# Issuing the next batch's node-feature load one batch earlier on the sync queue of the two-layer graph kernel

A Trainium2 kernel in raw Bass, reviewed for correctness before it was run.

## The reference

~~~python
import numpy as np
import jax
import jax.numpy as jnp
def _softmax(x, axis=-1):
    return jax.nn.softmax(x, axis=axis)
def _gelu(x):
    return jax.nn.gelu(x, approximate=True)
def _silu(x):
    return jax.nn.silu(x)
def _sigmoid(x):
    return jax.nn.sigmoid(x)
def _layernorm(x, axis=-1, eps=1e-05):
    m = jnp.mean(x, axis=axis, keepdims=True)
    v = jnp.var(x, axis=axis, keepdims=True)
    return (x - m) / jnp.sqrt(v + eps)
def _scatter_add(tgt, idx, src, axis=0):
    return tgt.at[idx].add(src)
def _segment_sum(src, seg, n):
    return jax.ops.segment_sum(src, seg, n)
kernel_name = 'mk_adj_resnorm_d2_adj_r2_e969e7'
def setup_inputs(seed: int=0):
    np.random.seed(seed)
    _w = jnp.asarray
    def _rec_inputs():
        import jax
        import jax.numpy as jnp
        _gk = jax.random.key(seed)
        x = -0.0002928 + 1 * jax.random.normal(jax.random.fold_in(_gk, 1), (8, 1024, 128), jnp.float32)
        _w = (1.0 + jnp.arange(1024, dtype=jnp.float32)) ** (-0.5)
        _w = _w / _w.mean()
        _pij = jnp.clip(0.00195312 * _w[:, None] * _w[None, :], 0.0, 1.0)
        _a = jax.random.uniform(jax.random.fold_in(_gk, 2), (8, 1024, 1024)) < _pij
        _af = _a.astype(jnp.float32)
        adj = _af
        return (x, adj)
    x, adj = _rec_inputs()
    def _L0_gnn_setup():
        import jax, jax.numpy as jnp
        import numpy as np
        H = 128
        EPS_RENORM = 1e-10
        EPS_LN = 1e-12
        key = jax.random.key(seed)
        ks = jax.random.split(key, 10)
        B, N = (8, 1024)
        hidden_state = jax.random.normal(ks[0], (B, N, H), dtype=jnp.float32)
        adjacency_matrix = jax.random.randint(ks[1], (B, N, N), 0, 2).astype(jnp.float32)
        def lin(kw, kb):
            W = jax.random.normal(kw, (H, H), dtype=jnp.float32) * (2.0 / (H + H)) ** 0.5
            bound = 1.0 / np.sqrt(H)
            b = jax.random.uniform(kb, (H,), minval=-bound, maxval=bound, dtype=jnp.float32)
            return (W, b)
        Wl, bl = lin(ks[2], ks[3])
        Ws, bs = lin(ks[4], ks[5])
        Wr, br = lin(ks[6], ks[7])
        ln_w = jnp.ones((H,), dtype=jnp.float32)
        ln_b = jnp.zeros((H,), dtype=jnp.float32)
        return {'hidden_state': hidden_state, 'adjacency_matrix': adjacency_matrix, 'Wl': Wl, 'bl': bl, 'Ws': Ws, 'bs': bs, 'Wr': Wr, 'br': br, 'ln_w': ln_w, 'ln_b': ln_b}
    _L0_gnn_all = _L0_gnn_setup()
    _L0_gnn_in = {k: v for k, v in _L0_gnn_all.items() if k in ('Wl', 'bl', 'Ws', 'bs', 'Wr', 'br', 'ln_w', 'ln_b')}
    del _L0_gnn_all
    def _L1_gnn_setup():
        import jax, jax.numpy as jnp
        import numpy as np
        B, N, C_IN, C_OUT = (8, 1024, 128, 128)
        key = jax.random.key(seed)
        k1, k2, k3 = jax.random.split(key, 3)
        x = jax.random.normal(k1, (B, N, C_IN), dtype=jnp.float32)
        adj = jax.random.uniform(k2, (B, N, N), dtype=jnp.float32)
        limit = float(np.sqrt(6.0 / (C_IN + C_OUT)))
        weight = jax.random.uniform(k3, (C_IN, C_OUT), minval=-limit, maxval=limit, dtype=jnp.float32)
        bias = jnp.zeros((C_OUT,), dtype=jnp.float32)
        return {'x': x, 'adj': adj, 'weight': weight, 'bias': bias}
    _L1_gnn_all = _L1_gnn_setup()
    _L1_gnn_in = {k: v for k, v in _L1_gnn_all.items() if k in ('weight', 'bias')}
    del _L1_gnn_all
    return {'x': x, 'adj': adj, 'L0_gnn_Wl': _L0_gnn_in['Wl'], 'L0_gnn_bl': _L0_gnn_in['bl'], 'L0_gnn_Ws': _L0_gnn_in['Ws'], 'L0_gnn_bs': _L0_gnn_in['bs'], 'L0_gnn_Wr': _L0_gnn_in['Wr'], 'L0_gnn_br': _L0_gnn_in['br'], 'L0_gnn_ln_w': _L0_gnn_in['ln_w'], 'L0_gnn_ln_b': _L0_gnn_in['ln_b'], 'L1_gnn_weight': _L1_gnn_in['weight'], 'L1_gnn_bias': _L1_gnn_in['bias']}
def reference(x, adj, L0_gnn_Wl, L0_gnn_bl, L0_gnn_Ws, L0_gnn_bs, L0_gnn_Wr, L0_gnn_br, L0_gnn_ln_w, L0_gnn_ln_b, L1_gnn_weight, L1_gnn_bias):
    import jax
    import jax.numpy as jnp
    def _L0_gnn_ref(hidden_state, adjacency_matrix, Wl, bl, Ws, bs, Wr, br, ln_w, ln_b):
        import jax, jax.numpy as jnp
        import numpy as np
        H = 128
        EPS_RENORM = 1e-10
        EPS_LN = 1e-12
        B, N, Hd = hidden_state.shape
        temper = Hd ** 0.5
        u = jnp.einsum('bnh,bmh->bnm', hidden_state, hidden_state) / temper
        scores = jax.nn.softmax(u, axis=-1)
        delta = scores * adjacency_matrix
        att = delta / (jnp.sum(delta, axis=2, keepdims=True) + EPS_RENORM)
        i = jnp.arange(N)[:, None]
        j = jnp.arange(N)[None, :]
        att_left = jnp.where(j > i, att, 0.0)
        att_self = jnp.where(j == i, att, 0.0)
        att_right = jnp.where(j < i, att, 0.0)
        h_left = hidden_state @ Wl.T + bl
        h_self = hidden_state @ Ws.T + bs
        h_right = hidden_state @ Wr.T + br
        ctx = jnp.einsum('bnm,bmh->bnh', att_left, h_left) + jnp.einsum('bnm,bmh->bnh', att_self, h_self) + jnp.einsum('bnm,bmh->bnh', att_right, h_right)
        mu = jnp.mean(ctx, axis=-1, keepdims=True)
        var = jnp.mean((ctx - mu) ** 2, axis=-1, keepdims=True)
        o = ln_w * ((ctx - mu) / jnp.sqrt(var + EPS_LN)) + ln_b
        return jax.nn.relu(o)
    def _L1_gnn_ref(x, adj, weight, bias):
        import jax, jax.numpy as jnp
        import numpy as np
        B, N, C_IN, C_OUT = (8, 1024, 128, 128)
        d_inv_sqrt = (jnp.sum(adj, axis=-1) + 1e-05) ** (-0.5)
        adj_norm = d_inv_sqrt[..., :, None] * adj * d_inv_sqrt[..., None, :]
        support = jnp.einsum('bni,io->bno', x, weight)
        return jnp.einsum('bnm,bmo->bno', adj_norm, support) + bias
    x = _layernorm(x + _L0_gnn_ref(x, adj, L0_gnn_Wl, L0_gnn_bl, L0_gnn_Ws, L0_gnn_bs, L0_gnn_Wr, L0_gnn_br, L0_gnn_ln_w, L0_gnn_ln_b), axis=-1)
    x = _layernorm(x + _L1_gnn_ref(x, adj, L1_gnn_weight, L1_gnn_bias), axis=-1)
    return x
_drawn_inputs = setup_inputs
def setup_inputs(seed=0):
    import zlib
    import numpy as np
    out = dict(_drawn_inputs(seed))
    spreads = {'L0_gnn_ln_w': (1.0, 0.2), 'L0_gnn_ln_b': (0.0, 0.1), 'L1_gnn_bias': (0.0, 0.1)}
    factors = {'L0_gnn_bl': 3.313, 'L0_gnn_bs': 8.0}
    for name, (base, spread) in spreads.items():
        noise = np.random.default_rng([zlib.crc32(name.encode()), seed]).standard_normal(out[name].shape)
        drawn = base * np.exp(spread * noise) if base else spread * noise
        out[name] = jnp.asarray(drawn.astype(out[name].dtype))
    for name, factor in factors.items():
        out[name] = (out[name] * factor).astype(out[name].dtype)
    return out
~~~

## The kernel before

This version passed the check below.

~~~python
from contextlib import ExitStack
import concourse.bass as bass
from concourse import mybir
F32 = mybir.dt.float32
F32R = mybir.dt.float32r
ALU = mybir.AluOpType
ACT = mybir.ActivationFunctionType
AX = mybir.AxisListType
P = 128
Q = 32
EPS_RENORM = 1e-10
EPS_CTX = 1e-12
EPS_LN = 1e-5
EPS_DEG = 1e-5
def wait(eng, sem, value):
    if value > 0:
        eng.wait_ge(sem, value)
def two_layer_graph_kernel(nc, x, adj, Wl, bl, Ws, bs, Wr, br, ln_w, ln_b, W1, b1, out):
    B, N, H = x.shape
    NB = N // P
    HB = NB // 2
    HALF = N // 2
    NQ = P // Q
    MOVES = 16 * NQ * NQ
    SHRINK = float(H) ** -0.25
    assert H == P and NB == 8 and HALF == 512
    with ExitStack() as ctx:
        def sb(name, shape, dt=F32):
            return ctx.enter_context(nc.sbuf_tensor(name, shape, dt))
        def pb(name, shape):
            return ctx.enter_context(nc.psum_tensor(name, shape, F32))
        def sem(name):
            return ctx.enter_context(nc.semaphore(name))
        parts = sb("parts", [P, 3, P])
        wraw = sb("wraw", [P, 3, H])
        wT_hi = sb("wT_hi", [P, 3 * H], F32R)
        wT_lo = sb("wT_lo", [P, 3 * H], F32R)
        bias_bc = sb("bias_bc", [P, 3 * H])
        w1_sb = sb("w1_sb", [P, H])
        lnw_bc = sb("lnw_bc", [P, H])
        lnb_bc = sb("lnb_bc", [P, H])
        b1_bc = sb("b1_bc", [P, H])
        x_rows = sb("x_rows", [P, 2, NB, H])
        xT_hi = sb("xT_hi", [P, N], F32R)
        xT_lo = sb("xT_lo", [P, N], F32R)
        h_sum = sb("h_sum", [P, 2, NB, 3 * H])
        a_rows = sb("a_rows", [P, NB, N])
        a_blk = sb("a_blk", [P, NB, NQ, NB, Q])
        aT = sb("aT", [P, NB, NQ, NB, Q])
        e_rows = sb("e_rows", [P, 2, N])
        d_rows = sb("d_rows", [P, 2, N])
        dT = sb("dT", [P, 2, NB, P])
        dM = sb("dM", [P, 2, 3, P])
        yT = sb("yT", [P, 2, HALF])
        c_rows = sb("c_rows", [P, 2, HB, H])
        x1p = sb("x1p", [P, NB, H])
        x1b = sb("x1b", [P, NB, H])
        fin = sb("fin", [P, 2, HB, H])
        junk = sb("junk", [P, N], mybir.dt.bfloat16)
        nmax = sb("nmax", [P, 2])
        zsum = sb("zsum", [P, NB])
        dsum = sb("dsum", [P, NB])
        deg = sb("deg", [P, NB])
        vdeg = sb("vdeg", [P, NB])
        dinv = sb("dinv", [P, NB])
        minus_half = sb("minus_half", [P, HB])
        rn = sb("rn", [P, 2, HB])
        floor = sb("floor", [P, 2, HB])
        NORMS = ("c", "x", "f")
        stats = {k: sb(f"stats_{k}", [P, 2, HB, 3]) for k in NORMS}
        nmean = {k: sb(f"nmean_{k}", [P, 2, HB]) for k in ("c", "x")}
        var = {k: sb(f"var_{k}", [P, 2, HB]) for k in NORMS}
        power = {k: sb(f"power_{k}", [P, 2, HB]) for k in NORMS}
        scale = {"c": power["c"], "x": sb("scale_x", [P, 2, HB])}
        shift = {k: sb(f"shift_{k}", [P, 2, HB]) for k in ("c", "x")}
        ps_u = pb("ps_u", [P, N])
        ps_d = pb("ps_d", [P, NB, P])
        ps_c = pb("ps_c", [P, 2, HALF])
        ps_y = pb("ps_y", [P, HALF])
        ps_m = pb("ps_m", [P, HALF])
        const_in = sem("const_in")
        bias_in = sem("bias_in")
        bcast_in = sem("bcast_in")
        w1_in = sem("w1_in")
        const_gp = sem("const_gp")
        const_t = sem("const_t")
        const_hi = sem("const_hi")
        const_ok = sem("const_ok")
        x_in = sem("x_in")
        a_in = [sem(f"a_in{i}") for i in range(NB)]
        xt_tr = sem("xt_tr")
        xt_hi = sem("xt_hi")
        xt_split = sem("xt_split")
        h_ready = sem("h_ready")
        h_added = sem("h_added")
        u_ready = sem("u_ready")
        nmax_ready = sem("nmax_ready")
        exp_done = sem("exp_done")
        d_ready = sem("d_ready")
        dt_tr = sem("dt_tr")
        dt_out = sem("dt_out")
        mask_done = sem("mask_done")
        ctx_done = sem("ctx_done")
        a_turned = sem("a_turned")
        a_moved = [sem(f"a_moved{g}") for g in range(2)]
        deg_done = sem("deg_done")
        deg_added = sem("deg_added")
        dinv_ready = sem("dinv_ready")
        c_sum = sem("c_sum")
        c_step = sem("c_step")
        c_var = sem("c_var")
        c_power = sem("c_power")
        c_scale = sem("c_scale")
        c_norm = sem("c_norm")
        affine_w = sem("affine_w")
        affine_b = sem("affine_b")
        x_step = sem("x_step")
        x_var = sem("x_var")
        x_power = sem("x_power")
        x_mul = sem("x_mul")
        x_scale = sem("x_scale")
        x1p_ready = sem("x1p_ready")
        x1b_mul = sem("x1b_mul")
        x1b_ready = sem("x1b_ready")
        y_done = sem("y_done")
        yT_ready = sem("yT_ready")
        o_ready = sem("o_ready")
        o_read = sem("o_read")
        f_step = sem("f_step")
        f_var = sem("f_var")
        f_power = sem("f_power")
        f_norm = sem("f_norm")
        fin_free = [sem(f"fin_free{h}") for h in range(2)]
        ident = parts[:, 2, :]
        def x_block_rows(t, b, r0, r1):
            v = t[bass.ds(b, 1), r0:r1, :]
            return v.rearrange("o (j p) h -> p (o j) h", p=P)
        def block_rows(t, b, i):
            return t[bass.ds(b, 1), i * P:(i + 1) * P, :].rearrange("o p m -> (o p) m")
        def blocks_of(half):
            return slice(HB * half, HB * (half + 1))
        def bc(t):
            return t[:, :].rearrange("p (a h) -> p a h", a=1).to_broadcast([P, HB, H])
        def y_bank(b, half):
            return ps_u[:, 0:HALF] if b == B - 1 and half else ps_y[:, :]
        def o_bank(b, half):
            return ps_d[:, 0:HB, :].rearrange("p j c -> p (j c)") if b == B - 1 and half else ps_m[:, :]
        def means(norm, half):
            return stats[norm][:, half, :, 1]
        def squares(norm, half):
            return stats[norm][:, half, :, 2]
        def affine_on(eng, b, half):
            n = 2 * b + half
            c = c_rows[:, half, :, :]
            eng.wait_ge(c_norm, n + 1)
            eng.tensor_tensor(c, c, bc(lnw_bc), ALU.mult).then_inc(affine_w, 1)
            eng.wait_ge(affine_w, n + 1)
            eng.tensor_tensor(c, c, bc(lnb_bc), ALU.add).then_inc(affine_b, 1)
        def norm_f_on(eng, b, half):
            n = 2 * b + half
            eng.wait_ge(f_power, n + 1)
            for k in range(HB):
                v = fin[:, half, k, :]
                last = eng.tensor_scalar(v, v, stats["f"][:, half, k, 1:2], power["f"][:, half, k:k + 1],
                                         ALU.subtract, ALU.mult)
            last.then_inc(f_norm, 1)
        block = ctx.enter_context(nc.Block())
        @block.sync
        def _(sp):
            def load_x(b):
                wait(sp, xt_tr, 2 * (b - 1))
                wait(sp, x_step, 4 * (b - 1))
                sp.dma_start(x_rows[:, b % 2, :, :], x_block_rows(x, b, 0, N)).then_inc(x_in, 16)
            def load_a(b, i):
                g = NB * b + i
                wait(sp, d_ready, g - NB + 1)
                wait(sp, a_turned, g - NB + 1)
                wait(sp, deg_done, g - NB + 1)
                sp.dma_start(a_rows[:, i, :], block_rows(adj, b, i)).then_inc(a_in[i], 16)
            def move_blocks(b, half):
                sp.wait_ge(a_turned, NB * b + HB * (half + 1))
                wait(sp, y_done, 2 * (b - 1) + half + 1)
                for q in range(NQ):
                    for m in range(NQ):
                        sp.dma_start(aT[m * Q:(m + 1) * Q, blocks_of(half), q, :, :],
                                     a_blk[q * Q:(q + 1) * Q, blocks_of(half), m, :, :])\
                          .then_inc(a_moved[half], 16)
            def load_weights():
                for k, w in enumerate((Wl, Wr, Ws)):
                    sp.dma_start(wraw[:, k, :], w).then_inc(const_in, 16)
            def load_biases():
                for k, v in enumerate((bl, br, bs)):
                    sp.dma_start(bias_bc[:, k * H:(k + 1) * H], v.partition_broadcast(P)).then_inc(bias_in, 16)
            def load_norm_constants():
                for t, v in ((lnw_bc, ln_w), (lnb_bc, ln_b), (b1_bc, b1)):
                    sp.dma_start(t[:, :], v.partition_broadcast(P)).then_inc(bcast_in, 16)
            def store(b, half):
                sp.wait_ge(f_norm, 2 * b + half + 1)
                sp.dma_start(x_block_rows(out, b, half * HALF, (half + 1) * HALF), fin[:, half, :, :])\
                  .then_inc(fin_free[half], 16)
            def first_batch(b):
                load_x(b)
                load_a(b, 0)
                load_weights()
                load_a(b, 1)
                load_biases()
                load_a(b, 2)
                load_norm_constants()
                load_a(b, 3)
                load_a(b, 4)
                load_a(b, 5)
                load_a(b, 6)
                move_blocks(b, 0)
            def batch(b, p):
                load_x(b)
                load_a(p, 7)
                load_a(b, 0)
                load_a(b, 1)
                load_a(b, 2)
                load_a(b, 3)
                load_a(b, 4)
                move_blocks(p, 1)
                load_a(b, 5)
                move_blocks(b, 0)
                load_a(b, 6)
                store(p, 0)
                store(p, 1)
            def last_batch(p):
                load_a(p, 7)
                move_blocks(p, 1)
                store(p, 0)
                store(p, 1)
            first_batch(0)
            for b in range(1, B):
                batch(b, b - 1)
            last_batch(B - 1)
        @block.tensor
        def _(pe):
            def split_matmul(o, hi_l, lo_l, hi_r, lo_r):
                pe.matmul(o, hi_l, hi_r, start=True, stop=False)
                pe.matmul(o, hi_l, lo_r, start=False, stop=False)
                return pe.matmul(o, lo_l, hi_r, start=False, stop=True)
            def m_read_x(b, k):
                pe.wait_ge(xt_split, 2 * b + k + 1)
            def m_read_h(b, j):
                pe.wait_ge(h_added, NB * b + j + 1)
            def m_read_o(b, half):
                wait(pe, o_read, 2 * b + half + 1)
            def turn_x(b, k):
                pe.wait_ge(x_in, 16 * (b + 1))
                for j in range(HB):
                    last = pe.transpose(ps_m[:, j * P:(j + 1) * P], x_rows[:, b % 2, HB * k + j, :], ident)
                last.then_inc(xt_tr, 1)
            def turn_weights():
                pe.wait_ge(const_in, 16 * 3)
                for k in range(3):
                    last = pe.transpose(ps_y[:, k * H:(k + 1) * H], wraw[:, k, :], ident)
                last.then_inc(const_t, 1)
            def scores(b, i):
                g = NB * b + i
                pe.wait_ge(xt_split, 2 * (b + 1))
                wait(pe, exp_done, g)
                s = slice(i * P, (i + 1) * P)
                for k in range(2):
                    c = slice(k * HALF, (k + 1) * HALF)
                    last = split_matmul(ps_u[:, c], xT_hi[:, s], xT_lo[:, s], xT_hi[:, c], xT_lo[:, c])
                last.then_inc(u_ready, 1)
            def project(b, j):
                pe.wait_ge(xt_split, 2 * b + j // HB + 1)
                if b == 0 and j == 0:
                    pe.wait_ge(const_ok, 1)
                s = slice(j * P, (j + 1) * P)
                split_matmul(ps_m[:, 0:3 * H], xT_hi[:, s], xT_lo[:, s], wT_hi[:, :], wT_lo[:, :])\
                    .then_inc(h_ready, 1)
            def turn_d(b, i):
                g = NB * b + i
                pe.wait_ge(d_ready, g + 1)
                wait(pe, dt_out, g)
                for j in range(NB):
                    last = pe.transpose(ps_d[:, j, :], d_rows[:, i % 2, j * P:(j + 1) * P], ident)
                last.then_inc(dt_tr, 1)
            def context_far(b, i):
                g, half = NB * b + i, i // HB
                pe.wait_ge(dt_out, g + 1)
                pe.wait_ge(h_added, NB * (b + 1))
                if i % HB == 0:
                    wait(pe, c_norm, 2 * (b - 1) + half + 1)
                o = ps_c[:, half, (i % HB) * P:(i % HB + 1) * P]
                for t, j in enumerate(j for j in range(NB) if j != i):
                    k = 0 if j > i else 1
                    pe.matmul(o, dT[:, i % 2, j, :], h_sum[:, b % 2, j, k * H:(k + 1) * H],
                              start=t == 0, stop=False)
            def context_near(b, i):
                g, half = NB * b + i, i // HB
                pe.wait_ge(mask_done, g + 1)
                o = ps_c[:, half, (i % HB) * P:(i % HB + 1) * P]
                for k in range(3):
                    last = pe.matmul(o, dM[:, i % 2, k, :], h_sum[:, b % 2, i, k * H:(k + 1) * H],
                                     start=False, stop=k == 2)
                last.then_inc(ctx_done, 1)
            def gather(b, half, j0, j1):
                pe.wait_ge(a_moved[half], MOVES * (b + 1))
                pe.wait_ge(x1p_ready, 2 * b + (j1 - 1) // HB + 1)
                if j0 == 0:
                    if b == B - 1 and half:
                        pe.wait_ge(exp_done, NB * B)
                    else:
                        wait(pe, yT_ready, 2 * b + half)
                for j in range(j0, j1):
                    last = pe.matmul(y_bank(b, half), x1p[:, j, :],
                                     aT[:, blocks_of(half), :, j, :].rearrange("p i q c -> p (i q) c"),
                                     start=j == 0, stop=j == NB - 1)
                if j1 == NB:
                    last.then_inc(y_done, 1)
            def second_product(b, half):
                pe.wait_ge(yT_ready, 2 * b + half + 1)
                pe.wait_ge(w1_in, 32)
                for j in range(HB):
                    last = pe.matmul(o_bank(b, half)[:, j * P:(j + 1) * P], yT[:, half, j * P:(j + 1) * P],
                                     w1_sb[:, :], start=True, stop=True)
                last.then_inc(o_ready, 1)
            def first_batch(b):
                turn_x(b, 0)
                m_read_x(b, 0)
                turn_x(b, 1)
                turn_weights()
                m_read_x(b, 1)
                project(b, 0)
                scores(b, 0)
                m_read_h(b, 0)
                project(b, 1)
                m_read_h(b, 1)
                project(b, 2)
                scores(b, 1)
                m_read_h(b, 2)
                project(b, 3)
                m_read_h(b, 3)
                project(b, 4)
                turn_d(b, 0)
                m_read_h(b, 4)
                project(b, 5)
                scores(b, 2)
                m_read_h(b, 5)
                project(b, 6)
                turn_d(b, 1)
                m_read_h(b, 6)
                project(b, 7)
                scores(b, 3)
                context_far(b, 0)
                context_near(b, 0)
                context_far(b, 1)
                turn_d(b, 2)
                scores(b, 4)
                context_near(b, 1)
                context_far(b, 2)
                turn_d(b, 3)
                scores(b, 5)
                context_near(b, 2)
                turn_d(b, 4)
                context_far(b, 3)
                scores(b, 6)
                context_near(b, 3)
                context_far(b, 4)
                turn_d(b, 5)
                scores(b, 7)
                context_near(b, 4)
            def batch(b, p):
                m_read_o(p - 1, 1)
                m_read_h(p, 7)
                turn_x(b, 0)
                context_far(p, 5)
                m_read_x(b, 0)
                turn_x(b, 1)
                turn_d(p, 6)
                context_near(p, 5)
                m_read_x(b, 1)
                project(b, 0)
                scores(b, 0)
                m_read_h(b, 0)
                project(b, 1)
                turn_d(p, 7)
                context_far(p, 6)
                m_read_h(b, 1)
                project(b, 2)
                context_near(p, 6)
                scores(b, 1)
                context_far(p, 7)
                m_read_h(b, 2)
                project(b, 3)
                context_near(p, 7)
                m_read_h(b, 3)
                project(b, 4)
                gather(p, 0, 0, 1)
                turn_d(b, 0)
                scores(b, 2)
                gather(p, 0, 1, 2)
                m_read_h(b, 4)
                project(b, 5)
                gather(p, 0, 2, 3)
                m_read_h(b, 5)
                project(b, 6)
                gather(p, 0, 3, 4)
                m_read_h(b, 6)
                project(b, 7)
                turn_d(b, 1)
                context_far(b, 0)
                context_near(b, 0)
                scores(b, 3)
                context_far(b, 1)
                turn_d(b, 2)
                context_near(b, 1)
                gather(p, 0, 4, 8)
                scores(b, 4)
                m_read_h(b, 7)
                second_product(p, 0)
                gather(p, 1, 0, 4)
                gather(p, 1, 4, 8)
                scores(b, 5)
                m_read_o(p, 0)
                second_product(p, 1)
                turn_d(b, 3)
                context_far(b, 2)
                context_near(b, 2)
                turn_d(b, 4)
                scores(b, 6)
                context_far(b, 3)
                context_near(b, 3)
                context_far(b, 4)
                turn_d(b, 5)
                scores(b, 7)
                context_near(b, 4)
            def last_batch(p):
                context_far(p, 5)
                turn_d(p, 6)
                context_near(p, 5)
                turn_d(p, 7)
                context_far(p, 6)
                context_near(p, 6)
                context_far(p, 7)
                context_near(p, 7)
                gather(p, 0, 0, 2)
                gather(p, 1, 0, 2)
                gather(p, 0, 2, 3)
                gather(p, 1, 2, 3)
                gather(p, 0, 3, 4)
                gather(p, 1, 3, 4)
                gather(p, 0, 4, 5)
                gather(p, 1, 4, 5)
                gather(p, 0, 5, 8)
                gather(p, 1, 5, 6)
                m_read_o(p - 1, 1)
                second_product(p, 0)
                gather(p, 1, 6, 8)
                second_product(p, 1)
            pe.wait_ge(const_gp, 6)
            first_batch(0)
            for b in range(1, B):
                batch(b, b - 1)
            last_batch(B - 1)
        @block.scalar
        def _(act):
            def weights():
                act.wait_ge(const_t, 1)
                act.activation(wT_hi[:, :], ps_y[:, 0:3 * H], ACT.Copy, scale=1.0 / SHRINK).then_inc(const_hi, 1)
            def x_high(b, k):
                act.wait_ge(xt_tr, 2 * b + k + 1)
                wait(act, u_ready, NB * b)
                wait(act, h_ready, NB * b)
                act.activation(xT_hi[:, k * HALF:(k + 1) * HALF], ps_m[:, :], ACT.Copy, scale=SHRINK)\
                   .then_inc(xt_hi, 1)
            def exps(b, i):
                g = NB * b + i
                act.wait_ge(nmax_ready, g + 1)
                wait(act, d_ready, g - 1)
                wait(act, c_sum, 2 * (b - 1) + i // HB + 1)
                act.activation(e_rows[:, i % 2, :], ps_u[:, :], ACT.Exp, bias=nmax[:, i % 2:i % 2 + 1],
                               accum_out=zsum[:, i:i + 1]).then_inc(exp_done, 1)
            def d_out(b, i):
                g = NB * b + i
                wait(act, ctx_done, g - 1)
                act.wait_ge(dt_tr, g + 1)
                act.activation(dT[:, i % 2, :, :], ps_d[:, :, :], ACT.Copy).then_inc(dt_out, 1)
            def degree(b, i):
                wait(act, deg_done, NB * b + i)
                wait(act, deg_added, 2 * (b - 1) + i // HB + 1)
                act.wait_ge(a_in[i], 16 * (b + 1))
                act.activation(junk[:, :], a_rows[:, i, :], ACT.Copy, accum_out=deg[:, i:i + 1])\
                   .then_inc(deg_done, 1)
            def normalize(out_, in_, norm, half):
                for k in range(HB):
                    last = act.activation(out_[:, k, :], in_[:, k, :], ACT.Identity,
                                          bias=shift[norm][:, half, k:k + 1],
                                          scale=scale[norm][:, half, k:k + 1])
                return last
            def norm_c(b, half):
                n = 2 * b + half
                act.wait_ge(c_scale, n + 1)
                wait(act, x1b_ready, n - 1)
                wait(act, x1p_ready, n - 1)
                normalize(c_rows[:, half, :, :], ps_c[:, half, :].rearrange("p (k h) -> p k h", h=H), "c", half)\
                    .then_inc(c_norm, 1)
            def norm_x(b, half):
                act.wait_ge(x_scale, 2 * b + half + 1)
                wait(act, y_done, 2 * b)
                normalize(x1p[:, blocks_of(half), :], c_rows[:, half, :, :], "x", half).then_inc(x1p_ready, 1)
            def y_out(b, half):
                n = 2 * b + half
                act.wait_ge(y_done, n + 1)
                wait(act, o_ready, n - 1)
                act.activation(yT[:, half, :], y_bank(b, half), ACT.Copy).then_inc(yT_ready, 1)
            def first_batch(b):
                x_high(b, 0)
                x_high(b, 1)
                weights()
                degree(b, 0)
                exps(b, 0)
                degree(b, 1)
                exps(b, 1)
                d_out(b, 0)
                exps(b, 2)
                degree(b, 2)
                d_out(b, 1)
                degree(b, 3)
                exps(b, 3)
                degree(b, 4)
                d_out(b, 2)
                exps(b, 4)
                d_out(b, 3)
                exps(b, 5)
            def batch(b, p):
                d_out(p, 4)
                exps(p, 6)
                degree(p, 5)
                d_out(p, 5)
                x_high(b, 0)
                exps(p, 7)
                x_high(b, 1)
                norm_c(p, 0)
                d_out(p, 6)
                d_out(p, 7)
                exps(b, 0)
                degree(p, 6)
                degree(p, 7)
                norm_x(p, 0)
                exps(b, 1)
                degree(b, 0)
                norm_c(p, 1)
                d_out(b, 0)
                degree(b, 1)
                degree(b, 2)
                exps(b, 2)
                d_out(b, 1)
                norm_x(p, 1)
                degree(b, 3)
                exps(b, 3)
                d_out(b, 2)
                y_out(p, 0)
                degree(b, 4)
                exps(b, 4)
                y_out(p, 1)
                d_out(b, 3)
                exps(b, 5)
            def last_batch(p):
                d_out(p, 4)
                degree(p, 5)
                exps(p, 6)
                degree(p, 6)
                d_out(p, 5)
                norm_c(p, 0)
                exps(p, 7)
                d_out(p, 6)
                d_out(p, 7)
                norm_x(p, 0)
                degree(p, 7)
                norm_c(p, 1)
                norm_x(p, 1)
                y_out(p, 0)
                y_out(p, 1)
            first_batch(0)
            for b in range(1, B):
                batch(b, b - 1)
            last_batch(B - 1)
            for half in range(2):
                act.wait_ge(fin_free[half], 16 * B)
        @block.vector
        def _(dve):
            def f(t):
                return t.bitcast(F32)
            def weights():
                dve.wait_ge(const_hi, 1)
                dve.scalar_tensor_tensor(out=wT_lo[:, :], in0=ps_y[:, 0:3 * H], scalar=1.0 / SHRINK,
                                         in1=f(wT_hi[:, :]), op0=ALU.mult, op1=ALU.subtract)\
                   .then_inc(const_ok, 1)
            def x_low(b, k):
                dve.wait_ge(xt_hi, 2 * b + k + 1)
                c = slice(k * HALF, (k + 1) * HALF)
                dve.scalar_tensor_tensor(out=xT_lo[:, c], in0=ps_m[:, :], scalar=SHRINK, in1=f(xT_hi[:, c]),
                                         op0=ALU.mult, op1=ALU.subtract).then_inc(xt_split, 1)
            def add_bias(b, j):
                if b == 0 and j == 0:
                    dve.wait_ge(bias_in, 48)
                wait(dve, ctx_done, NB * (b - 1))
                dve.wait_ge(h_ready, NB * b + j + 1)
                dve.tensor_tensor(h_sum[:, b % 2, j, :], ps_m[:, 0:3 * H], bias_bc[:, :], ALU.add)\
                   .then_inc(h_added, 1)
            def row_max(b, i):
                g = NB * b + i
                dve.wait_ge(u_ready, g + 1)
                dve.tensor_reduce(nmax[:, i % 2:i % 2 + 1], ps_u[:, :], AX.X, ALU.max, negate=True)\
                   .then_inc(nmax_ready, 1)
            def masked(b, i):
                g = NB * b + i
                dve.wait_ge(exp_done, g + 1)
                dve.wait_ge(a_in[i], 16 * (b + 1))
                wait(dve, dt_tr, g - 1)
                dve.tensor_tensor_reduce(out=d_rows[:, i % 2, :], in0=e_rows[:, i % 2, :],
                                         in1=a_rows[:, i, :], scale=1.0, scalar=0.0, op0=ALU.mult,
                                         op1=ALU.add, accum_out=dsum[:, i:i + 1]).then_inc(d_ready, 1)
            def turn_blocks(b, i):
                dve.wait_ge(a_in[i], 16 * (b + 1))
                wait(dve, a_moved[i // HB], MOVES * b)
                dve.transpose(a_blk[:, i, :, :, :],
                              a_rows[:, i, :].rearrange("p (j m c) -> p m j c", m=NQ, c=Q))\
                   .then_inc(a_turned, 1)
            def row_stats(v, norm, half):
                for k in range(0, HB, 2):
                    last = dve.bn_stats(stats[norm][:, half, k:k + 2, :].rearrange("p a t -> p (a t)"),
                                        v[:, k:k + 2, :].rearrange("p a h -> p h a"))
                return last
            def stats_c(b, half):
                n, blocks = 2 * b + half, blocks_of(half)
                dve.wait_ge(d_ready, NB * b + HB * (half + 1))
                dve.wait_ge(exp_done, NB * b + HB * (half + 1))
                dve.scalar_tensor_tensor(out=rn[:, half, :], in0=zsum[:, blocks], scalar=EPS_RENORM,
                                         in1=dsum[:, blocks], op0=ALU.mult, op1=ALU.add).then_inc(c_sum, 1)
                dve.wait_ge(ctx_done, NB * b + HB * (half + 1))
                row_stats(ps_c[:, half, :].rearrange("p (k h) -> p k h", h=H), "c", half).then_inc(c_step, 1)
                dve.wait_ge(c_sum, n + 1)
                dve.scalar_tensor_tensor(out=floor[:, half, :], in0=rn[:, half, :], scalar=EPS_CTX,
                                         in1=rn[:, half, :], op0=ALU.mult, op1=ALU.mult).then_inc(c_step, 1)
                dve.wait_ge(c_step, 2 * (n + 1))
                dve.scalar_tensor_tensor(out=var["c"][:, half, :], in0=squares("c", half), scalar=1.0 / H,
                                         in1=floor[:, half, :], op0=ALU.mult, op1=ALU.add).then_inc(c_var, 1)
                dve.tensor_scalar(nmean["c"][:, half, :], means("c", half), -1.0, None, ALU.mult)\
                   .then_inc(c_var, 1)
            def affine(b, half):
                dve.wait_ge(bcast_in, 48)
                affine_on(dve, b, half)
            def stats_x(b, half):
                n = 2 * b + half
                dve.wait_ge(affine_b, n + 1)
                dve.wait_ge(x_in, 16 * (b + 1))
                c = c_rows[:, half, :, :]
                dve.scalar_tensor_tensor(out=c, in0=c, scalar=0.0, in1=x_rows[:, b % 2, blocks_of(half), :],
                                         op0=ALU.max, op1=ALU.add).then_inc(x_step, 1)
                dve.wait_ge(x_step, 2 * n + 1)
                row_stats(c, "x", half).then_inc(x_step, 1)
                dve.wait_ge(x_step, 2 * n + 2)
                dve.tensor_scalar(var["x"][:, half, :], squares("x", half), 1.0 / H, EPS_LN, ALU.mult, ALU.add)\
                   .then_inc(x_var, 1)
                dve.tensor_scalar(nmean["x"][:, half, :], means("x", half), -1.0, None, ALU.mult)\
                   .then_inc(x_var, 1)
            def add_out(b, half):
                n = 2 * b + half
                dve.wait_ge(o_ready, n + 1)
                wait(dve, fin_free[half], 16 * b)
                dve.wait_ge(x1b_ready, n + 1)
                dve.wait_ge(dinv_ready, n + 1)
                for k in range(HB):
                    i = HB * half + k
                    last = dve.scalar_tensor_tensor(out=fin[:, half, k, :], in0=o_bank(b, half)[:, k * P:(k + 1) * P],
                                                    scalar=dinv[:, i:i + 1], in1=x1b[:, i, :],
                                                    op0=ALU.mult, op1=ALU.add)
                last.then_inc(o_read, 1)
            def stats_f(b, half):
                n = 2 * b + half
                dve.wait_ge(o_read, n + 1)
                row_stats(fin[:, half, :, :], "f", half).then_inc(f_step, 1)
                dve.wait_ge(f_step, n + 1)
                dve.tensor_scalar(var["f"][:, half, :], squares("f", half), 1.0 / H, EPS_LN, ALU.mult, ALU.add)\
                   .then_inc(f_var, 1)
            def norm_f(b, half):
                norm_f_on(dve, b, half)
            def first_batch(b):
                x_low(b, 0)
                turn_blocks(b, 0)
                x_low(b, 1)
                weights()
                add_bias(b, 0)
                row_max(b, 0)
                add_bias(b, 1)
                turn_blocks(b, 1)
                add_bias(b, 2)
                masked(b, 0)
                add_bias(b, 3)
                row_max(b, 1)
                add_bias(b, 4)
                add_bias(b, 5)
                masked(b, 1)
                row_max(b, 2)
                add_bias(b, 6)
                turn_blocks(b, 2)
                add_bias(b, 7)
                turn_blocks(b, 3)
                row_max(b, 3)
                masked(b, 2)
                turn_blocks(b, 4)
                masked(b, 3)
                row_max(b, 4)
                turn_blocks(b, 5)
                masked(b, 4)
                row_max(b, 5)
            def batch(b, p):
                turn_blocks(p, 6)
                masked(p, 5)
                row_max(p, 6)
                stats_c(p, 0)
                masked(p, 6)
                row_max(p, 7)
                x_low(b, 0)
                turn_blocks(p, 7)
                x_low(b, 1)
                masked(p, 7)
                add_bias(b, 0)
                row_max(b, 0)
                add_bias(b, 1)
                stats_x(p, 0)
                add_bias(b, 2)
                masked(b, 0)
                row_max(b, 1)
                add_bias(b, 3)
                stats_c(p, 1)
                masked(b, 1)
                add_bias(b, 4)
                row_max(b, 2)
                add_bias(b, 5)
                add_bias(b, 6)
                add_bias(b, 7)
                stats_x(p, 1)
                masked(b, 2)
                turn_blocks(b, 0)
                turn_blocks(b, 1)
                row_max(b, 3)
                turn_blocks(b, 2)
                turn_blocks(b, 3)
                turn_blocks(b, 4)
                masked(b, 3)
                add_out(p, 0)
                stats_f(p, 0)
                row_max(b, 4)
                turn_blocks(b, 5)
                masked(b, 4)
                row_max(b, 5)
                add_out(p, 1)
                stats_f(p, 1)
            def last_batch(p):
                turn_blocks(p, 6)
                masked(p, 5)
                row_max(p, 6)
                stats_c(p, 0)
                masked(p, 6)
                row_max(p, 7)
                turn_blocks(p, 7)
                masked(p, 7)
                stats_x(p, 0)
                stats_c(p, 1)
                affine(p, 1)
                stats_x(p, 1)
                add_out(p, 0)
                stats_f(p, 0)
                add_out(p, 1)
                stats_f(p, 1)
                norm_f(p, 0)
                norm_f(p, 1)
            first_batch(0)
            for b in range(1, B):
                batch(b, b - 1)
            last_batch(B - 1)
        @block.gpsimd
        def _(pool):
            def constants():
                pool.memset(parts[:, 0:2, :], 1.0).then_inc(const_gp, 1)
                pool.memset(parts[:, 2, :], 0.0).then_inc(const_gp, 1)
                pool.memset(minus_half[:, :], -0.5).then_inc(const_gp, 1)
                pool.wait_ge(const_gp, 3)
                pool.affine_select(out=ident, in_=ident, compare_op=ALU.not_equal, fill=1.0,
                                   base=0, pattern=[[-1, P]], channel_multiplier=1).then_inc(const_gp, 1)
                for k, sign in ((0, 1), (1, -1)):
                    v = parts[:, k, :]
                    pool.affine_select(out=v, in_=v, compare_op=ALU.is_gt, fill=0.0, base=0,
                                       pattern=[[-sign, P]], channel_multiplier=sign).then_inc(const_gp, 1)
                for half in range(2):
                    rows = slice(half * (H // 2), (half + 1) * (H // 2))
                    pool.dma_start(w1_sb[rows, :], W1[rows, :]).then_inc(w1_in, 16)
                pool.wait_ge(const_gp, 6)
            def per_row(t):
                return t.rearrange("p (j a) -> p j a", a=1).to_broadcast([P, HB, H])
            def masks(b, i):
                g = NB * b + i
                pool.wait_ge(dt_out, g + 1)
                pool.tensor_tensor(dM[:, i % 2, :, :],
                                   dT[:, i % 2, i, :].rearrange("p (a c) -> p a c", a=1).to_broadcast([P, 3, P]),
                                   parts[:, :, :], ALU.mult).then_inc(mask_done, 1)
            def scale_c(b, half):
                n = 2 * b + half
                pool.wait_ge(c_var, 2 * (n + 1))
                pool.tensor_tensor(power["c"][:, half, :], var["c"][:, half, :], minus_half[:, :], ALU.pow)\
                    .then_inc(c_power, 1)
                pool.wait_ge(c_power, n + 1)
                pool.tensor_tensor(shift["c"][:, half, :], power["c"][:, half, :], nmean["c"][:, half, :], ALU.mult)\
                    .then_inc(c_scale, 1)
            def affine(b, half):
                pool.wait_ge(bcast_in, 48)
                affine_on(pool, b, half)
            def inverse_degree(b, half):
                n, blocks = 2 * b + half, blocks_of(half)
                pool.wait_ge(deg_done, NB * b + HB * (half + 1))
                wait(pool, o_read, n - 1)
                pool.tensor_scalar(vdeg[:, blocks], deg[:, blocks], EPS_DEG, None, ALU.add).then_inc(deg_added, 1)
                pool.wait_ge(deg_added, n + 1)
                pool.tensor_tensor(dinv[:, blocks], vdeg[:, blocks], minus_half[:, :], ALU.pow)\
                    .then_inc(dinv_ready, 1)
            def scale_x(b, half):
                n = 2 * b + half
                pool.wait_ge(x_var, 2 * (n + 1))
                pool.tensor_tensor(power["x"][:, half, :], var["x"][:, half, :], minus_half[:, :], ALU.pow)\
                    .then_inc(x_power, 1)
                pool.wait_ge(x_power, n + 1)
                pool.wait_ge(dinv_ready, n + 1)
                pool.tensor_tensor(scale["x"][:, half, :], power["x"][:, half, :], dinv[:, blocks_of(half)], ALU.mult)\
                    .then_inc(x_mul, 1)
                pool.wait_ge(x_mul, n + 1)
                pool.tensor_tensor(shift["x"][:, half, :], scale["x"][:, half, :], nmean["x"][:, half, :], ALU.mult)\
                    .then_inc(x_scale, 1)
            def rows_with_bias(b, half):
                n, blocks = 2 * b + half, blocks_of(half)
                pool.wait_ge(x_power, n + 1)
                wait(pool, o_read, n - 1)
                pool.tensor_tensor(x1b[:, blocks, :], c_rows[:, half, :, :], per_row(power["x"][:, half, :]), ALU.mult)\
                    .then_inc(x1b_mul, 1)
                pool.wait_ge(x1b_mul, n + 1)
                pool.tensor_tensor(x1b[:, blocks, :], x1b[:, blocks, :], bc(b1_bc), ALU.add)\
                    .then_inc(x1b_ready, 1)
            def scale_f(b, half):
                n = 2 * b + half
                pool.wait_ge(f_var, n + 1)
                pool.tensor_tensor(power["f"][:, half, :], var["f"][:, half, :], minus_half[:, :], ALU.pow)\
                    .then_inc(f_power, 1)
            def norm_f(b, half):
                norm_f_on(pool, b, half)
            def first_batch(b):
                masks(b, 0)
                masks(b, 1)
                masks(b, 2)
                masks(b, 3)
                inverse_degree(b, 0)
            def batch(b, p):
                masks(p, 4)
                masks(p, 5)
                scale_c(p, 0)
                affine(p, 0)
                masks(p, 6)
                masks(p, 7)
                scale_x(p, 0)
                rows_with_bias(p, 0)
                scale_c(p, 1)
                inverse_degree(p, 1)
                affine(p, 1)
                masks(b, 0)
                scale_x(p, 1)
                masks(b, 1)
                inverse_degree(b, 0)
                scale_f(p, 0)
                rows_with_bias(p, 1)
                masks(b, 2)
                norm_f(p, 0)
                masks(b, 3)
                scale_f(p, 1)
                norm_f(p, 1)
            def last_batch(p):
                masks(p, 4)
                scale_c(p, 0)
                masks(p, 5)
                affine(p, 0)
                masks(p, 6)
                masks(p, 7)
                scale_x(p, 0)
                scale_c(p, 1)
                rows_with_bias(p, 0)
                inverse_degree(p, 1)
                scale_x(p, 1)
                rows_with_bias(p, 1)
                scale_f(p, 0)
                scale_f(p, 1)
            constants()
            first_batch(0)
            for b in range(1, B):
                batch(b, b - 1)
            last_batch(B - 1)
_INS = ['x', 'adj', 'L0_gnn_Wl', 'L0_gnn_bl', 'L0_gnn_Ws', 'L0_gnn_bs', 'L0_gnn_Wr', 'L0_gnn_br',
        'L0_gnn_ln_w', 'L0_gnn_ln_b', 'L1_gnn_weight', 'L1_gnn_bias']
def kernel(**inputs):
    import numpy as _np
    import concourse.bacc as _bacc
    from concourse import mybir as _mybir
    from concourse.bass_utils import run_bass_kernel_spmd as _run
    nc = _bacc.Bacc("TRN2", target_bir_lowering=False, num_devices=1)
    arrays, args = {}, []
    for name in _INS:
        a = _np.ascontiguousarray(inputs[name])
        arrays[f"in_{name}_dram"] = a
        args.append(nc.dram_tensor(f"in_{name}_dram", a.shape, _mybir.dt.from_np(a.dtype), kind="ExternalInput").ap())
    shape = arrays["in_x_dram"].shape
    args.append(nc.dram_tensor("out_0_dram", shape, _mybir.dt.float32, kind="ExternalOutput").ap())
    two_layer_graph_kernel(nc, *args)
    r = _run(nc, [arrays], core_ids=[0])
    return r.results[0]["out_0_dram"]
~~~

## The change

The change prefetches `x` for the next batch, so that the tensor engine does not wait on a load queued at the head of the batch that needs it. `load_x(b + 1)` now goes out near the end of batch `b`'s input loads, and for batch 0 just after its first seven adjacency loads. `x_rows` already has two slots selected by `b % 2`, and `load_x` carries its own guards, `xt_tr` and `x_step`, for slot reuse. The last batch issues no further load.

~~~diff
--- before.py
+++ after.py
@@ -209,11 +209,11 @@
                 load_a(b, 3)
                 load_a(b, 4)
                 load_a(b, 5)
                 load_a(b, 6)
+                load_x(b + 1)
                 move_blocks(b, 0)
             def batch(b, p):
-                load_x(b)
                 load_a(p, 7)
                 load_a(b, 0)
                 load_a(b, 1)
                 load_a(b, 2)
@@ -222,8 +222,10 @@
                 move_blocks(p, 1)
                 load_a(b, 5)
                 move_blocks(b, 0)
                 load_a(b, 6)
+                if b + 1 < B:
+                    load_x(b + 1)
                 store(p, 0)
                 store(p, 1)
             def last_batch(p):
                 load_a(p, 7)
~~~

## The check

The check is the build for the chip, then a run in the instruction-level simulator with its race detector on. The run must end, and the outputs must be finite and agree with the reference within bounds. The ways it can end:

A. it passes
B. a data race: two accesses to the same memory (SBUF, PSUM or DRAM) that nothing orders, a PSUM bank conflict among them
C. a semaphore race: a wait that different increments can meet, or an increment or clear that is not ordered with a wait and can change what the wait sees
D. deadlock or hang: instructions wait on each other for ever, whether the build finds the cycle, the simulator stops, or the run times out
E. NaN or inf turns up in an output or on the way
F. wrong values: finite, but they differ from the reference by more than the check allows
G. a read of memory that was never written or still holds another tile's data, or an access out of bounds
H. the build refuses the kernel: no space, an operand or instruction that the hardware rules do not allow, or a check of the builder such as low-precision accumulation
I. the chip stops the program with an error

## The review, before the run

Only the sync program changes, so the objects at risk are `x_rows`, the semaphore `x_in`, and the order of waits on the sync queue.

**Load count.** `first_batch(0)` issues `load_x(0)` and `load_x(1)`. `batch(b, p)` issues `load_x(b + 1)` for b = 1..6, and `if b + 1 < B` stops at b = 7. That makes eight loads and a final `x_in` of 128, which matches `pe.wait_ge(x_in, 16 * (b + 1))`. Safe.

**Slot reuse in `x_rows`.** `load_x(b + 1)` overwrites the slot of batch b-1.
- Its guards become `xt_tr >= 2b` and `x_step >= 4b`.
- `turn_x` gives two increments of `xt_tr` per batch, and `stats_x` gives four of `x_step`. All readers of batch b-1 are therefore finished.
- `load_x(1)` has zero thresholds and writes the untouched slot 1. Safe as data.

**Deadlock.** In `batch(b, p)` the moved load follows `move_blocks(b, 0)`, which waits for `a_turned >= 8b + 4`.
- On the vector engine `turn_blocks(b, 3)` comes after `stats_x(p, 1)`, so `x_step >= 4b` already holds there.
- `xt_tr >= 2b` also holds already.
- The stores behind the load are not held up. No cycle.

**Increments of `x_in` against its waits.** One semaphore counts all the `x` loads, and intermediate values are waited on: 16 for batch 0, 32 for batch 1. Load k+1 must therefore not be in flight until load k is known to have landed.
- Steady state: `load_x(b + 1)` follows the wait on `a_turned >= 8b + 4`. `turn_blocks(b, 3)` follows `x_low(b, 1)`, which waits on `xt_hi`. That waits on `xt_tr`, and `turn_x(b, ...)` waits on `x_in >= 16(b + 1)`. Load b has been observed complete. Safe.
- Before the change, `load_x(1)` stood at the head of `batch(1, 0)`, behind `move_blocks(0, 0)` and its `a_turned >= 4`. The same chain covered it.
- Now `first_batch` issues `load_x(b + 1)` ahead of `move_blocks(b, 0)`, and nothing before it waits:
  - `load_x(0)` has thresholds -2 and -4.
  - `load_a(0, i)` for i = 0..6 has g - 8 + 1 = -7..-1.
  - The helper `wait` emits nothing for values at or below 0.
  - The weight, bias and norm-constant loads have no waits.
  - `load_x(1)` itself has thresholds 0 and 0.

Loads 0 and 1 can therefore be in flight together, each adding 16 to `x_in`. The wait in `turn_x(0, 0)`, `x_in >= 16`, can be met by increments of load 1, or by a mixture such as 10 + 6.

Sharing the sync queue does not order them. The Trainium skill's "DMA: Bandwidth & Descriptors" says a transfer's up to 16 engines finish independently. It adds that two transfers in flight on one semaphore can satisfy the earlier threshold before the earlier data has landed.

Load 0 has seven adjacency loads ahead of load 1, so simulated values are likely right. A race detector judges ordering rather than that lead. The kernel elsewhere respects the rule: `a_in` is one semaphore per block, `fin_free` and `a_moved` are one per half, and `const_in`, `bias_in` and `bcast_in` are waited only at their totals.

**Other buffers.** `a_rows`, `a_blk`, `aT`, `fin`, PSUM banks and all arithmetic are unchanged. No shape, dtype or allocation changes, so NaN, bounds and build failures are unlikely.

The place deserving least trust is `load_x(b + 1)` in `first_batch`, against the wait on `x_in >= 16`. Placing it after `move_blocks(b, 0)`, or using one `x_in` semaphore per slot, would close it.

Chances: A 17%, B 6%, C 72%, D 2%, E 0.5%, F 1%, G 0.5%, H 0.5%, I 0.5%.

Forecast: C

## The result

The version failed with a semaphore race.

~~~text
SemaphoreRace: SP (I-69) increments semaphore 108:x_in from 16 to 32 and is not ordered after PE (I-635)'s wait for it >= 16, which can be met by SP (I-52) (incremented it to 16) and also by this update: on hardware the wait may pass after either.
~~~

## The repair

A later version passed the same check. Against the failing version:

~~~diff
--- before.py
+++ after.py
@@ -86,7 +86,7 @@
         const_t = sem("const_t")
         const_hi = sem("const_hi")
         const_ok = sem("const_ok")
-        x_in = sem("x_in")
+        x_in = [sem(f"x_in{k}") for k in range(2)]
         a_in = [sem(f"a_in{i}") for i in range(NB)]
         xt_tr = sem("xt_tr")
         xt_hi = sem("xt_hi")
@@ -170,7 +170,7 @@
             def load_x(b):
                 wait(sp, xt_tr, 2 * (b - 1))
                 wait(sp, x_step, 4 * (b - 1))
-                sp.dma_start(x_rows[:, b % 2, :, :], x_block_rows(x, b, 0, N)).then_inc(x_in, 16)
+                sp.dma_start(x_rows[:, b % 2, :, :], x_block_rows(x, b, 0, N)).then_inc(x_in[b % 2], 16)
             def load_a(b, i):
                 g = NB * b + i
                 wait(sp, d_ready, g - NB + 1)
@@ -249,7 +249,7 @@
             def m_read_o(b, half):
                 wait(pe, o_read, 2 * b + half + 1)
             def turn_x(b, k):
-                pe.wait_ge(x_in, 16 * (b + 1))
+                pe.wait_ge(x_in[b % 2], 16 * (b // 2 + 1))
                 for j in range(HB):
                     last = pe.transpose(ps_m[:, j * P:(j + 1) * P], x_rows[:, b % 2, HB * k + j, :], ident)
                 last.then_inc(xt_tr, 1)
@@ -651,7 +651,7 @@
             def stats_x(b, half):
                 n = 2 * b + half
                 dve.wait_ge(affine_b, n + 1)
-                dve.wait_ge(x_in, 16 * (b + 1))
+                dve.wait_ge(x_in[b % 2], 16 * (b // 2 + 1))
                 c = c_rows[:, half, :, :]
                 dve.scalar_tensor_tensor(out=c, in0=c, scalar=0.0, in1=x_rows[:, b % 2, blocks_of(half), :],
                                          op0=ALU.max, op1=ALU.add).then_inc(x_step, 1)
~~~

## Why

The fault is the new `load_x(b + 1)` in the sync program's `first_batch`. It allows two `x` loads in flight on one semaphore while the tensor engine waits for an intermediate value of that semaphore.

**What the lines do.** Every call of `load_x` ended in `.then_inc(x_in, 16)`. `turn_x(0, 0)` and `turn_x(0, 1)` both execute `pe.wait_ge(x_in, 16 * (b + 1))`, which is 16 for batch 0. That wait means "batch 0 has landed" only if no later load can add to `x_in` before all 16 of load 0's own increments are in.

**Why nothing orders the second load.** The helper `wait` emits nothing for a value at or below zero.
- For `load_x(1)` the guards are `2 * (b - 1)` = 0 and `4 * (b - 1)` = 0.
- For `load_a(0, 0)` to `load_a(0, 6)` the thresholds run from -7 to -1.
- The weight, bias and norm-constant loads have no waits.

The first wait in the sync program is `sp.wait_ge(a_turned, NB * b + HB * (half + 1))` in `move_blocks`. The moved load stands just before it.

The instruction numbers agree with this. Between the two `x` loads stand seven adjacency loads and nine constant loads, 16 in all. If the numbers run consecutively, I-52 is `load_x(0)`, I-53 to I-68 are those 16, and I-69 is `load_x(1)`, with no wait among them. The tool therefore sees I-69 raise `x_in` from 16 to 32 without being ordered after PE's wait for 16, which either update can meet.

**Why the version before passed.** `load_x(1)` came after `move_blocks(0, 0)`. Its wait for `a_turned` >= 4 is met only after `turn_blocks(0, 3)`, which follows `x_low(0, 1)` in the vector program. That waits on `xt_hi`, which waits on `xt_tr`, which `turn_x` increments after its wait on `x_in`. The same chain covers the moved load in `batch`, because there it stands after `move_blocks(b, 0)`.

**The repair.** `x_in` becomes two semaphores, and `load_x` increments `x_in[b % 2]`. Loads 0 and 1 no longer share a count. The waits become `16 * (b // 2 + 1)`, 16 for each load made so far on that parity.

Within one parity, `load_x(b + 2)` waits for `xt_tr` >= 2(b + 1) and `x_step` >= 4(b + 1). Those values need both `turn_x` calls and both `stats_x` calls of batch b, each of which has already passed its own wait on that semaphore. So at most one load per semaphore is in flight, and each increment is ordered after the waits on the previous one. This cures the fault; it does not merely silence the check.

The edit in `stats_x` is needed because the semaphore's name and counts changed. Its wait was not part of this race: in the vector program `x_low(b + 1, 0)` precedes `stats_x(b, 0)`, so load b + 1 had already landed by then. The repair leaves the early issue in place, so its passing run shows that the check accepts the new position of the loads.

**Not settled.** The message does not say which of the two `turn_x` waits of batch 0 is I-635. Keeping one semaphore and placing the call after `move_blocks(b, 0)` in `first_batch` should also be ordered, by the chain above (not run).

## On a chip

It could do harm in principle: the Trainium skill's "DMA: Bandwidth & Descriptors" says a transfer's engines post their +1 independently, so the count can reach 16 with some increments from load 1 while part of load 0 is missing, and `turn_x` would then transpose stale rows of `x_rows`. Sixteen other loads are issued between the two, so one engine would have to lag far behind another, which makes it improbable but not excluded. This rests on that page and the code; no chip run is shown.

## The review in hindsight

The forecast C was right, and it named the call and the tensor engine's wait for `x_in >= 16` that the tool reported. The deciding step was evaluating every guard on the sync queue with numbers: `load_a` thresholds of -7 to -1, zero thresholds for `load_x(1)`, and a helper that emits nothing for them. That showed no wait at all between the two loads, where the version before had `move_blocks(0, 0)` in between.

One waiter was left unnamed. The steady-state argument followed only the tensor engine's wait on `x_in` and marked it "Safe". `stats_x` also waits on `x_in` for an intermediate value, one batch later in the vector program; the review did not name that waiter, but its chain covers it, since load b + 1 is issued only after load b has landed. The order in the vector program covers it too: `x_low(b, 0)` comes before `stats_x(p, 0)` in the vector program's `batch`, and it depends on the load of batch b having landed.

The two remedies it offered both fit the evidence. One semaphore per slot is the repair that passed; the later placement was not run.

## What to carry to other kernels

When a load is moved earlier to prefetch, list every wait on its completion semaphore for an intermediate value, and find what orders the new increment after that wait or after the load that it counts, or what shows that the waiter already knows the new load has landed. Work out the guards with real numbers for the first trips, because a helper that skips thresholds at or below zero can leave the prologue unordered even when the steady state is sound. Two loads in flight that are waited for separately need a semaphore each: a shared count does not say which load has landed, and being issued from the same queue does not supply that order.
